# Keeping the residual rows resident in SBUF through both attention layers: arena re-layout, mask double buffer, and removal of the x_mid round trip

A Trainium2 kernel in raw Bass, reviewed for correctness before it was run.

## The reference

~~~python
import numpy as np
import jax
import jax.numpy as jnp
def _softmax(x, axis=-1):
    return jax.nn.softmax(x, axis=axis)
def _gelu(x):
    return jax.nn.gelu(x, approximate=True)
def _silu(x):
    return jax.nn.silu(x)
def _sigmoid(x):
    return jax.nn.sigmoid(x)
def _layernorm(x, axis=-1, eps=1e-05):
    m = jnp.mean(x, axis=axis, keepdims=True)
    v = jnp.var(x, axis=axis, keepdims=True)
    return (x - m) / jnp.sqrt(v + eps)
def _scatter_add(tgt, idx, src, axis=0):
    return tgt.at[idx].add(src)
def _segment_sum(src, seg, n):
    return jax.ops.segment_sum(src, seg, n)
kernel_name = 'mk_adj_preln_d2_adj_r2_c309c0'
def setup_inputs(seed: int=0):
    np.random.seed(seed)
    _w = jnp.asarray
    def _rec_inputs():
        import jax
        import jax.numpy as jnp
        _gk = jax.random.key(seed)
        x = -0.000929 + 1 * jax.random.normal(jax.random.fold_in(_gk, 1), (8192, 128), jnp.float32)
        _a = jax.random.bernoulli(jax.random.fold_in(_gk, 2), 0.000976562, (8192, 8192))
        adj = _a.astype(jnp.int32)
        return (x, adj)
    x, adj = _rec_inputs()
    def _L0_gnn_setup():
        import jax, jax.numpy as jnp
        import numpy as np
        N = 4096
        IN_F = 128
        N_HID = 64
        OUT_F = 128
        NEG = -9000000000000000.0
        def _xavier(key, shape, gain=1.414):
            fan_in, fan_out = shape
            a = gain * np.sqrt(6.0 / (fan_in + fan_out))
            return jax.random.uniform(key, shape, jnp.float32, -a, a)
        key = jax.random.key(seed)
        k_h, k_adj, k_ws, k_wt, k_wc = jax.random.split(key, 5)
        h = jax.random.normal(k_h, (N, IN_F), dtype=jnp.float32)
        adj = jax.random.randint(k_adj, (N, N), 0, 2, dtype=jnp.int32)
        Ws = _xavier(k_ws, (IN_F, N_HID))
        Wt = _xavier(k_wt, (IN_F, N_HID))
        Wc = _xavier(k_wc, (IN_F, OUT_F))
        return {'h': h, 'adj': adj, 'Ws': Ws, 'Wt': Wt, 'Wc': Wc}
    _L0_gnn_all = _L0_gnn_setup()
    _L0_gnn_in = {k: v for k, v in _L0_gnn_all.items() if k in ('Ws', 'Wt', 'Wc')}
    del _L0_gnn_all
    def _L1_gnn_setup():
        import jax, jax.numpy as jnp
        import numpy as np
        N = 4096
        IN_F = 128
        OUT_F = 128
        ALPHA = 0.2
        NEG_INF = -9000000000000000.0
        key = jax.random.key(seed)
        k1, k2, k3, k4 = jax.random.split(key, 4)
        h = jax.random.normal(k1, (N, IN_F), dtype=jnp.float32)
        adj = jax.random.randint(k2, (N, N), 0, 2, dtype=jnp.int32)
        W = jax.random.normal(k3, (IN_F, OUT_F), dtype=jnp.float32) * (1.0 / np.sqrt(IN_F))
        limit = 1.414 * np.sqrt(6.0 / (2 * OUT_F + 1))
        a = jax.random.uniform(k4, (2 * OUT_F, 1), dtype=jnp.float32, minval=-limit, maxval=limit)
        return {'h': h, 'adj': adj, 'W': W, 'a': a}
    _L1_gnn_all = _L1_gnn_setup()
    _L1_gnn_in = {k: v for k, v in _L1_gnn_all.items() if k in ('W', 'a')}
    del _L1_gnn_all
    return {'x': x, 'adj': adj, 'L0_gnn_Ws': _L0_gnn_in['Ws'], 'L0_gnn_Wt': _L0_gnn_in['Wt'], 'L0_gnn_Wc': _L0_gnn_in['Wc'], 'L1_gnn_W': _L1_gnn_in['W'], 'L1_gnn_a': _L1_gnn_in['a']}
def reference(x, adj, L0_gnn_Ws, L0_gnn_Wt, L0_gnn_Wc, L1_gnn_W, L1_gnn_a):
    import jax
    import jax.numpy as jnp
    def _L0_gnn_ref(h, adj, Ws, Wt, Wc):
        import jax, jax.numpy as jnp
        import numpy as np
        N = 4096
        IN_F = 128
        N_HID = 64
        OUT_F = 128
        NEG = -9000000000000000.0
        def _xavier(key, shape, gain=1.414):
            fan_in, fan_out = shape
            a = gain * np.sqrt(6.0 / (fan_in + fan_out))
            return jax.random.uniform(key, shape, jnp.float32, -a, a)
        Whs = h @ Ws
        Wht = h @ Wt
        e = jnp.einsum('nh,mh->nm', Whs, Wht)
        z = jnp.where(adj > 0, e, jnp.asarray(NEG, e.dtype))
        alpha = jax.nn.softmax(z, axis=-1)
        Whc = h @ Wc
        h_prime = alpha @ Whc
        return h_prime
    def _L1_gnn_ref(h, adj, W, a):
        import jax, jax.numpy as jnp
        import numpy as np
        N = 4096
        IN_F = 128
        OUT_F = 128
        ALPHA = 0.2
        NEG_INF = -9000000000000000.0
        Wh = h @ W
        a1 = a[:OUT_F, 0]
        a2 = a[OUT_F:, 0]
        s1 = Wh @ a1
        s2 = Wh @ a2
        e = jax.nn.leaky_relu(s1[:, None] + s2[None, :], negative_slope=ALPHA)
        masked = jnp.where(adj > 0, e, NEG_INF)
        attention = jax.nn.softmax(masked, axis=1)
        h_prime = attention @ Wh
        return jax.nn.elu(h_prime)
    h = jnp.maximum(_layernorm(x, axis=-1), 0.0)
    x = x + _L0_gnn_ref(h, adj, L0_gnn_Ws, L0_gnn_Wt, L0_gnn_Wc)
    h = jnp.maximum(_layernorm(x, axis=-1), 0.0)
    x = x + _L1_gnn_ref(h, adj, L1_gnn_W, L1_gnn_a)
    return x
_drawn_inputs = setup_inputs
def setup_inputs(seed=0):
    import zlib
    import numpy as np
    out = dict(_drawn_inputs(seed))
    spreads = {}
    factors = {}
    for name, (base, spread) in spreads.items():
        noise = np.random.default_rng([zlib.crc32(name.encode()), seed]).standard_normal(out[name].shape)
        drawn = base * np.exp(spread * noise) if base else spread * noise
        out[name] = jnp.asarray(drawn.astype(out[name].dtype))
    for name, factor in factors.items():
        out[name] = (out[name] * factor).astype(out[name].dtype)
    return out
~~~

## The kernel before

This version passed the check below.

Parts that the change does not touch are left out, as marked.

~~~python
import math
from contextlib import ExitStack
import numpy as np
import concourse.bass as bass
from concourse import mybir
F32 = mybir.dt.float32
F16 = mybir.dt.float16
BF16 = mybir.dt.bfloat16
F8 = mybir.dt.float8e4
I32 = mybir.dt.int32
U32 = mybir.dt.uint32
ALU = mybir.AluOpType
ACT = mybir.ActivationFunctionType
AX_X = mybir.AxisListType.X
P = 128
D = 128
NHID = 64
STEPS = 8
LAG = 10
PRE = 16.0
SCORE = PRE * PRE
OFF = float(2 ** 53)
LOWEST = -3.0e38
FLOOR = -float(2 ** 40)
SLOPE = 0.2
SHIFT = 50.0
UNIT = 2.0 ** -90
NONE = 2.0 ** 84
DEPTH = 30.0
EPS = 1e-5
S2_LIMIT = 4.5
S1_LIMIT = 40.0
W_LIMIT = 4.0
BD = 32.0
VW = D + 1
MASK_LEAD = 2
SLOT = 32
QB = P // SLOT
XW = D + 4
BENT = (6, 7)
TOP_LIMIT = float(2 ** 50)
def gnn_kernel(nc, x, xB, adj, adjB, Ws, Wt, Wc, W1, a1, out, x_mid, sel, sel_pick):
    N = x.shape[0]
    TILES = N // P
    CW = N // STEPS
    MW = 2 * CW
    MCH = N // MW
    GW = 4 * P
    GROUPS = N // GW
    NB = TILES
    SB = NB // QB
    QCH = NB // 4
    assert CW == 2 * GW and TILES == 64 and D == P
    with ExitStack() as ctx:
        def sb(name, shape, dt):
            return ctx.enter_context(nc.sbuf_tensor(name, shape, dt))
        def pb(name, shape, dt):
            return ctx.enter_context(nc.psum_tensor(name, shape, dt))
        def sem(name):
            return ctx.enter_context(nc.semaphore(name))
        arena = sb("arena", [P, 6 * N], F32)
        def part(start, words, dt=F32):
            view = arena[:, start:start + words]
            return view if dt == F32 else view.bitcast(dt)
        ADJ, VALS, KP, QQ, MASK, CC, POSX, VS, PT, K2, MS, END, TOP = (
            0, 8192, 16384, 20480, 28672, 32768, 34816, 36864, 40992, 43040, 44064, 45088, 46080)
        y_rows = part(ADJ, N).rearrange("p (t d) -> p t d", d=D)
        c_vals = part(VALS, 8192, F16).rearrange("p (b v) -> p b v", v=2 * D)
        kp = part(KP, 4096, F16).rearrange("p (b k) -> p b k", k=2 * NHID)
        cq_hi = part(QQ, 4096, F16)
        cq_lo = part(QQ + 4096, 4096, F16)
        MASK_AT = (MASK, MASK + 2048, ADJ + 4096, ADJ + 6144)
        mask_8 = [part(at, 2048, F8).rearrange("p (b n) -> p b n", n=P) for at in MASK_AT]
        mask_u = [part(at, 2048, U32).rearrange("p (b w) -> p b w", w=P // 4) for at in MASK_AT]
        pick = part(CC, 1024, F8).rearrange("p (u b s) -> p u b s", u=2, s=SLOT)
        pick_w = part(CC, 1024, F16).rearrange("p (u n) -> p u n", u=2)
        posx = part(POSX, NB // 2, F16)
        pos_top = part(POSX + NB // 2, NB // 2, F16)
        v_sel = part(VS, 2 * SB * VW).rearrange("p (r s v) -> p r s v", r=2, v=VW)
        p_T = part(PT, 2048)
        k_sel = part(K2, 1024, F16)
        m_sel = part(MS, 1024, F16).rearrange("p (u s w) -> p u s w", u=2, w=P // 2)
        m_sel8 = part(MS, 1024, F8).rearrange("p (r s n) -> p r s n", r=2, n=P)
        assert VS + 2 * SB * VW <= PT and END <= TOP
        ind_raw = part(TOP + 2048, NB)
        row_max = part(TOP + 2048 + NB, NB)
        mx_b = part(TOP + 2304, P)
# ... lines 88 to 90 left out
        tri_f = part(TOP + 2560, P)
        tri = part(TOP + 2688, P // 2, F16)
        off_i = part(TOP + 2752, P // 2, BF16)
        ones_b = part(TOP + 2816, P // 2, BF16)
        slot_i = part(TOP + 2880, SLOT, I32)
        slots = part(TOP + 2912, SLOT // 2, F16)
        ind = part(TOP + 2992, NB // 2, F16)
        wv = part(VALS, NB * XW, F16).rearrange("p (b l v) -> p b l v", l=2, v=XW)
        assert NB * XW <= QQ - VALS
        r_row = part(QQ, N)
        bdv = part(MASK, 2 * 4 * XW).rearrange("p (r i v) -> p r i v", r=2, v=XW)
        ca_rep = part(MASK + 8 * XW, 2 * P).rearrange("p (k n) -> p k n", k=2)
        x1_sel = part(VS, 2 * SB * XW).rearrange("p (r s v) -> p r s v", r=2, v=XW)
        W1A = VS + 2 * SB * XW
        w_raw = [part(at, 2048).rearrange("p (s n) -> p s n", n=P) for at in (W1A, 5120)]
        w_msk = part(W1A + 2048, 4096).rearrange("p (r s n) -> p r s n", r=2, n=P)
        assert W1A + 6144 <= TOP + 2304 and 5120 + 2048 <= VALS
        m_in = part(MASK + 2048, 1024, F16).rearrange("p (r n) -> p r n", r=2)
        m_in8 = part(MASK + 2048, 1024, F8).rearrange("p (r s n) -> p r s n", r=2, n=P)
        tot = part(0, STEPS * VW).rearrange("p (n v) -> p n v", v=VW)
        x8 = part(2048, STEPS * D).rearrange("p (n d) -> p n d", d=D)
        y8 = part(3072, STEPS * D).rearrange("p (n d) -> p n d", d=D)
        e8 = part(4096, STEPS * D).rearrange("p (n d) -> p n d", d=D)
        z = part(0, 2 * N).rearrange("p (b n) -> p b n", b=2)
        adj_sb = part(2 * N, N, I32).rearrange("p (j n) -> p j n", j=MCH)
        off_sb = part(3 * N, N // 4, BF16).rearrange("p (b n) -> p b n", b=4)
        vals = part(3 * N + N // 4, N, F16).rearrange("p (t v) -> p t v", v=2 * D)
        QK = 4 * N + N // 4
        qk = part(QK, 3 * N // 2, F16).rearrange("p (k n) -> p k n", k=3)
        q_hi, q_lo, k_hl = qk[:, 0, :], qk[:, 1, :], qk[:, 2, :]
        s_row = part(QK, N)
        p_hi = part(5 * N + 3 * N // 4, N // 8, F16).rearrange("p (r n) -> p r n", r=4)
        p_lo = part(5 * N + 7 * N // 8, N // 8, F16).rearrange("p (r n) -> p r n", r=4)
        ga_rep = part(QK + N, 2 * P).rearrange("p (k n) -> p k n", k=2)
        x_all = [part(at, N).rearrange("p (t d) -> p t d", d=D) for at in (VS, ADJ, N, N)]
        X_LOADS = (1, None, 2, 3)
        h_sb = [part(at, 2 * GW).rearrange("p (b n) -> p b n", b=2) for at in (TOP, TOP, 0, 0)]
        hT_sb = [part(at + 2 * GW, 2 * GW).rearrange("p (b n) -> p b n", b=2) for at in (TOP, TOP, 0, 0)]
        a_reps = [None, ca_rep, None, ga_rep]
        x_midB = x_mid.rearrange("(p t) d -> p t d", p=P)
        SPANS = [((0, 16), (16, 32), (32, 64)), ((0, 48), (48, 64)), ((0, TILES),), ((0, TILES),)]
        BEFORE = [0, 3, 5, 6]
        EARLY = 2
        PREFIX_AT = (11, 15)
        x_t = sb("x_t", [P, 2, D], F32)
        y_t = sb("y_t", [P, 2, D], F32)
        u_t = sb("u_t", [P, 4, D], F32)
        ident = sb("ident", [P, P], F32)
        w_sb = sb("w_sb", [P, 3, P], F32)
# ... lines 140 to 174 left out
        KV = NHID + D
# ... lines 176 to 222 left out
        mean_ready = sem("mean_ready")
        rows_ready = sem("rows_ready")
        parts_made = sem("parts_made")
        decided = sem("decided")
        compared = sem("compared")
        differ_ready = sem("differ_ready")
        differ_ps = sem("differ_ps")
        decided_redo = sem("decided_redo")
        adj_in = [[sem(f"adj_in{b}_{c}") for c in range(4)] for b in range(2)]
        adj_early = [[sem(f"adj_early{b}_{c}") for c in range(4)] for b in range(2)]
        evac_settled = sem("evac_settled")
        ind_max = sem("ind_max")
        ind_ready = sem("ind_ready")
        pre_ready = sem("pre_ready")
        posx_ready = sem("posx_ready")
        pick_ready = sem("pick_ready")
        pos_kept = sem("pos_kept")
        pick_out = [sem(f"pick_out{b}") for b in range(2)]
        kg_done = sem("kg_done")
        k_evac = sem("k_evac")
        vg_done = sem("vg_done")
        v_evac = sem("v_evac")
        mg_done = sem("mg_done")
        m_evac = sem("m_evac")
        m_out = [sem(f"m_out{b}") for b in range(2)]
        sc_done = sem("sc_done")
        part_max = sem("part_max")
        mx_ready = sem("mx_ready")
        mx_turned = sem("mx_turned")
        top_done = sem("top_done")
        max_done = sem("max_done")
        p_done = sem("p_done")
        pv_done = sem("pv_done")
        inv_done = sem("inv_done")
        y_ready = sem("y_ready")
        x_in = [sem(f"x_in{b}") for b in range(2)]
        y_out = [sem(f"y_out{b}") for b in range(2)]
        m_ld = [sem(f"m_ld{b}") for b in range(2)]
        pick_ld = [sem(f"pick_ld{b}") for b in range(2)]
        xg_done = sem("xg_done")
        xg_evac = sem("xg_evac")
        w_made = sem("w_made")
        bend_done = sem("bend_done")
        act_settled = sem("act_settled")
        w_act = sem("w_act")
        w_ready = sem("w_ready")
        xv_done = sem("xv_done")
        tot_in = sem("tot_in")
        fin0_done = sem("fin0_done")
        fin1_done = sem("fin1_done")
        h8_ready = sem("h8_ready")
        h8_exp = sem("h8_exp")
        x8_in = sem("x8_in")
        elu_part = sem("elu_part")
        y8_ready = sem("y8_ready")
        y8_out = sem("y8_out")
        g_adj_in = [sem(f"g_adj_in{j}") for j in range(MCH)]
        mask_act = sem("mask_act")
        mask_pool = sem("mask_pool")
        g_sc_ready = sem("g_sc_ready")
        masked = sem("masked")
        max_ready = sem("max_ready")
# ... lines 285 to 298 left out
        PREP = TILES // 4
        HALF = STEPS // 2
        BATCHES = [(j, 0, STEPS) for j in range(STEPS - 1)] + [(STEPS - 1, 0, HALF), (STEPS - 1, HALF, STEPS)]
        NGRP = 4
        def wait(eng, s, value):
            if not (isinstance(value, int) and value <= 0):
                eng.wait_ge(s, value)
        def within(t, lo, hi):
            return not isinstance(t, int) or lo <= t < hi
        def tile_sweep(eng, step, fetched=True):
# ... lines 309 to 356 left out
        def _(sp):
            def load_rows(src, mode, quarters=range(4)):
                n = TILES // 4
                for q in quarters:
                    rows = slice(q * n, (q + 1) * n)
                    sp.dma_start(x_all[mode][:, rows, :], src[:, rows, :]).then_inc(xall_in[q], 16)
            def load_weights():
                sp.dma_start(w_sb[:, 0, 0:NHID], Ws).then_inc(w_in, 16)
                sp.dma_start(w_sb[:, 0, NHID:2 * NHID], Ws).then_inc(w_in, 16)
                sp.dma_start(w_sb[:, 1, 0:NHID], Wt).then_inc(w_in, 16)
                sp.dma_start(w_sb[:, 1, NHID:2 * NHID], Wt).then_inc(w_in, 16)
                sp.dma_start(w_sb[:, 2, :], Wc).then_inc(w_in, 16)
                with nc.allow_non_contiguous_dma(reason="256 numbers"):
                    sp.dma_start(a_sb[:, :], a1.rearrange("(k d) o -> d (k o)", k=2)).then_inc(w_in, 16)
            def load_x(t, b):
                sp.dma_start(x_t[:, b, :], x[bass.ts(t, P), :]).then_inc(x_in[b], 16)
            def store_y(t, b):
                sp.wait_ge(y_ready, t + 1)
                sp.dma_start(x_midB[:, bass.ds(t, 1), :].rearrange("p o d -> p (o d)"),
                             y_rows[:, bass.ds(t, 1), :].rearrange("p o d -> p (o d)")).then_inc(y_out[b], 16)
            def store_mask(t, b):
                sp.wait_ge(m_evac, t * 4 + 4)
                sp.dma_start(sel[bass.ds(t, 1), :, :].rearrange("o p n -> p (o n)"),
                             m_sel[:, b, :, :].rearrange("p s w -> p (s w)")).then_inc(m_out[b], 16)
            def store_pick(t, b):
                sp.wait_ge(pick_ready, t + 1)
                sp.dma_start(sel_pick[bass.ds(t, 1), :, :].rearrange("o p n -> p (o n)"), pick_w[:, b, :]
                             ).then_inc(pick_out[b], 16)
            def tile_io(i, b):
                if there(i, 1):
                    store_pick(i - 1, 1 - b)
                if there(i, 2):
                    store_mask(i - 2, b)
                if there(i, 4):
                    store_y(i - 4, b)
                if within(i, 4, TILES + 2):
                    load_x(i - 2, b)
                if isinstance(i, int) and i == 4:
                    sp.wait_ge(mean_ready, 1)
                    sp.dma_start(w_sb[:, 0, :], W1).then_inc(w_in, 16)
            load_rows(xB, 0, (0,))
            load_weights()
            load_rows(xB, 0, (1, 2, 3))
            load_x(0, 0)
            load_x(1, 1)
            tile_sweep(sp, tile_io, fetched=False)
            sp.wait_ge(y_out[0], 16 * (TILES // 2))
            sp.wait_ge(y_out[1], 16 * (TILES // 2))
            sp.wait_ge(m_out[0], 16 * (TILES // 2))
            sp.wait_ge(m_out[1], 16 * (TILES // 2))
            sp.wait_ge(pick_out[0], 16 * (TILES // 2))
            sp.wait_ge(pick_out[1], 16 * (TILES // 2))
            def load_selection(t, b):
                wait(sp, xg_done, t * 6 - 6)
                sp.dma_start(pick_w[:, b, :], sel_pick[bass.ds(t, 1), :, :].rearrange("o p n -> p (o n)")
                             ).then_inc(pick_ld[b], 16)
                wait(sp, w_ready, t * 2 - 2)
                sp.dma_start(m_in[:, b, :], sel[bass.ds(t, 1), :, :].rearrange("o p n -> p (o n)")
                             ).then_inc(m_ld[b], 16)
            for t in range(2):
                load_selection(t, t)
            def selected_keys():
                def batch_io(j, u):
                    if j or u >= 2:
                        load_selection(j * STEPS + u, u % 2)
                    if u == 6:
                        wait(sp, y8_ready, j)
                        sp.dma_start(x8[:, :, :], x_midB[:, bass.ts(j, STEPS), :]).then_inc(x8_in, 16)
                        if not isinstance(j, int) or j:
                            sp.dma_start(out[bass.ts(j - 1, CW), :].rearrange("(n p) d -> p n d", p=P), y8[:, :, :]
                                         ).then_inc(y8_out, 16)
                def last_store():
                    for k in range(2):
                        at = slice(k * HALF, k * HALF + HALF)
                        rows = slice((STEPS - 1) * CW + k * HALF * P, (STEPS - 1) * CW + (k + 1) * HALF * P)
                        sp.wait_ge(y8_ready, STEPS + k)
                        sp.dma_start(out[rows, :].rearrange("(n p) d -> p n d", p=P), y8[:, at, :]
                                     ).then_inc(y8_out, 16)
                    sp.wait_ge(y8_out, 16 * (STEPS + 1))
                batch_sweep(batch_io, last_store)
            def layer_io(layer):
                base = layer * TILES
                src, dst = (x, x_mid) if layer == 0 else (x_mid, out)
                def row_io(t, b, load_adj=True, load_x=True, store=True):
                    tau = t + base
                    if load_adj:
                        for j in range(MCH):
                            wait(sp, mask_act, tau * MCH + (j + 1 - MCH))
                            wait(sp, mask_pool, tau * MCH + (j + 1 - MCH))
                            sp.dma_start(adj_sb[:, j, :],
                                         adj[bass.ts(t, P), j * MW:(j + 1) * MW]).then_inc(g_adj_in[j], 16)
                    wait(sp, g_y_ready, tau - 2)
                    if load_x:
                        sp.dma_start(x_t[:, 1 - b, :], src[bass.ts(t - 1, P), :]).then_inc(g_x_in[1 - b], 16)
                    if store:
                        sp.dma_start(dst[bass.ts(t - 3, P), :], y_t[:, 1 - b, :]).then_inc(g_y_out[1 - b], 16)
                row_io(0, 0, load_x=False, store=False)
                row_io(1, 1, store=False)
# ... lines 455 to 474 left out
        def _(pool):
            nc.gpsimd.memset(ident[:, :], 0.0).then_inc(ident0, 1)
            pool.wait_ge(ident0, 1)
            nc.gpsimd.affine_select(out=ident[:, :], in_=ident[:, :], compare_op=ALU.not_equal, fill=1.0,
                                    base=0, pattern=[[-1, P]], channel_multiplier=1).then_inc(ident_ready, 1)
            nc.gpsimd.memset(tri_f[:, :], 1.0).then_inc(tri0, 1)
            pool.wait_ge(tri0, 1)
            nc.gpsimd.affine_select(out=tri_f[:, :], in_=tri_f[:, :], compare_op=ALU.is_ge, fill=0.0,
                                    base=0, pattern=[[1, P]], channel_multiplier=-1).then_inc(const_pool, 1)
# ... lines 484 to 486 left out
            def make_h(G, b, mode):
                tiles = range(G * NGRP + 2, G * NGRP + NGRP)
                for k, (lo, hi) in enumerate(SPANS[mode]):
                    if lo <= tiles[0] < hi:
                        pool.wait_ge(rstd_ready, BEFORE[mode] + k + 1)
                if mode == 0:
                    pool.wait_ge(xall_in[G // 4], 16)
                else:
                    pool.wait_ge(y_ready, (G + 1) * NGRP)
                wait(pool, hT_ps_ready, mode * PREP + G - 1)
                for i, tile in enumerate(tiles):
                    last = nc.gpsimd.tensor_scalar(h_sb[mode][:, b, (2 + i) * P:(3 + i) * P], x_all[mode][:, tile, :],
                                                   rstd[:, 2, tile:tile + 1], rstd[:, 3, tile:tile + 1],
                                                   ALU.mult, ALU.add)
                last.then_inc(h_pool, 1)
            def load_chunk(t, c):
                if t >= 4:
                    last = t - 2 if t >= 6 else t - 4
                    pool.wait_ge(mg_done, last * 4 + (c + 1))
                landed = adj_early if 2 <= t < 4 else adj_in
                pool.dma_start(mask_8[t if t < 4 else t % 2][:, c * QCH:(c + 1) * QCH, :], adjB[t, c, :, :, :]
                               ).then_inc(landed[t % 2][c], 16)
            pool.wait_ge(xall_in[3], 16)
            for c in range(4):
                load_chunk(0, c)
            for G in range(PREP):
                make_h(G, G % 2, 0)
                if G < 12:
                    load_chunk(1 + G // 4, G % 4)
            for t in range(4, TILES):
                for c in range(4):
                    load_chunk(t, c)
            for G in range(PREP):
                make_h(G, G % 2, 1)
            def mask(tau, m):
                pool.wait_ge(g_adj_in[m // 2], 16 * (tau + 1))
                wait(pool, masked, tau * STEPS + (m - 3))
                pool.sem_inc(pool_settled, 1)
                nc.gpsimd.tensor_scalar(off_sb[:, m % 4, :], adj_sb[:, m // 2, CW:2 * CW], 0.0, OFF,
                                        ALU.is_le, ALU.mult).then_inc(mask_pool, 1)
            def masks(layer):
# ... lines 528 to 537 left out
        def _(pe):
# ... lines 539 to 584 left out
            def prepare(mode):
# ... lines 586 to 590 left out
                for b in range(2):
                    if mode == 1 and b == 1:
                        pe.wait_ge(y_ready, TILES)
                    project(b, b, base, mode)
                    transpose_h(b + 2, b, mode)
# ... lines 596 to 625 left out
                            last = nc.tensor.matmul(vg_ps[j * SLOT:(j + 1) * SLOT, s * D:(s + 1) * D],
                                                    pick[:, b, k, :], c_vals[:, k, l * D:(l + 1) * D],
                                                    start=(l == 0), stop=(l == 1), skip_group_check=True)
                last.then_inc(vg_done, 1)
            def pick_mask(t, b, q):
                if q == 0:
                    pe.wait_ge(pick_ready, t + 1)
                wait(pe, m_evac, t * 4 + q)
                settle()
                mask = mask_8[t if isinstance(t, int) and t < 4 else b]
                for s in range(4):
                    for j in range(QB):
                        k = (q * 4 + s) * QB + j
                        last = nc.tensor.matmul(mg_ps[j * SLOT:(j + 1) * SLOT, s * P:(s + 1) * P],
                                                pick[:, b, k, :], mask[:, k, :],
                                                start=True, stop=True, skip_group_check=True)
                last.then_inc(mg_done, 1)
            def scores(t, b, q):
                pe.wait_ge(k_evac, t * 4 + (q + 1))
# ... lines 645 to 657 left out
            def turn_maximum(t):
                pe.wait_ge(mx_ready, t + 1)
                wait(pe, y_ready, t - 1)
                nc.tensor.transpose(mx_ps, mx_b[:, :], ident[:, :]).then_inc(mx_turned, 1)
            def weigh(t, b, g):
                pe.wait_ge(p_done, t * 2 + (g // 2 + 1))
                pe.wait_ge(v_evac, t * 4 + (g + 1))
                if g == 0:
                    wait(pe, y_ready, t)
                    pe.wait_ge(top_done, min(t + 2, TILES) if isinstance(t, int) else t + 2)
                    nc.tensor.matmul(pv_ps, ones_b[:, :], mean_rows[0], start=True, stop=False, skip_group_check=True)
                for k in range(4):
# ... lines 670 to 839 left out
        def _(act):
# ... lines 841 to 859 left out
            def copy_hT(G, b, base):
# ... lines 861 to 863 left out
                nc.scalar.activation(hT_sb[mode][:, b, :], tr_ps[:, b, :] if mode else ctr_ps[b], ACT.Relu,
                                     accum_out=h_sums[:, mode, bass.ds(G, 1)]).then_inc(hT_ready, 1)
            def high_parts(G, b, base, mode):
                act.wait_ge(proj_ready, G + base + 1)
# ... lines 868 to 887 left out
            def rows(G, mode):
# ... lines 889 to 893 left out
                else:
                    act.wait_ge(y_ready, (G + 1) * NGRP)
                make_h(G, G % 2, mode)
            def second_preparation():
# ... lines 898 to 963 left out
            def take_mask(t, b, q):
                act.wait_ge(mg_done, t * 4 + (q + 1))
                if q == 0:
                    wait(act, m_out[b], (t - b) * 8)
# ... lines 968 to 1004 left out
            def take_rows(t, b, g):
                act.wait_ge(xg_done, t * 6 + (g + 1))
                n = min(3, SB - 3 * g)
                nc.scalar.activation(x1_sel[:, b, 3 * g:3 * g + n, :].rearrange("p s v -> p (s v)"),
                                     xg_ps[g % 3][:, 0:n * XW], ACT.Copy).then_inc(xg_evac, 1)
            for g in range(6):
                take_rows(0, 0, g)
            def bend(t, b, h):
# ... lines 1013 to 1026 left out
                last.then_inc(w_act, 1)
            def take_sum(t, b, u, batch):
                act.wait_ge(xv_done, t * 2 + 2)
                if u == 0:
                    wait(act, h8_ready, batch)
                nc.scalar.activation(tot[:, u, :], xv_ps[b], ACT.Copy).then_inc(tot_in, 1)
            def exp_h(j):
                at = slice(*BATCHES[j][1:])
                act.wait_ge(h8_ready, j + 1)
                nc.scalar.activation(e8[:, at, :], y8[:, at, :], ACT.Exp).then_inc(h8_exp, 1)
            def selected_keys():
                def step(j, u):
# ... lines 1039 to 1054 left out
                batch_sweep(step, last)
            def mask(tau, m):
                act.wait_ge(g_adj_in[m // 2], 16 * (tau + 1))
                wait(act, masked, tau * STEPS + (m - 3))
# ... lines 1059 to 1116 left out
        def _(dve):
# ... lines 1118 to 1131 left out
            def row_moments(mode, tile):
                nc.vector.bn_stats(stat[:, tile, :], x_all[mode][:, tile, :]).then_inc(moments, 1)
            def all_moments(mode, q):
                quarter = TILES // 4
# ... lines 1136 to 1143 left out
            def variances(mode, k):
                lo, hi = SPANS[mode][k]
                at = slice(lo, hi)
                dve.wait_ge(moments, TILES * mode + hi)
                link(nc.vector.tensor_tensor(rstd[:, 0, at], stat[:, at, 1], stat[:, at, 4], ALU.subtract))
                nc.vector.tensor_tensor(mean2[:, at], stat[:, at, 1], stat[:, at, 4], ALU.add)
# ... lines 1150 to 1152 left out
                link(nc.vector.scalar_tensor_tensor(rstd[:, 1, at], rstd[:, 1, at], 1.0 / D, rstd[:, 2, at],
                                                    ALU.mult, ALU.add))
                nc.vector.tensor_scalar(rstd[:, 1, at], rstd[:, 1, at], EPS, None, ALU.add).then_inc(var_ready, 1)
            def scales(mode, k):
                at = slice(*SPANS[mode][k])
# ... lines 1158 to 1227 left out
                    if more:
                        copy_hT(G + 2, b, mode)
                for b in range(2):
                    group(b, b, True)
                group_sweep(dve, mode, lambda G, b: group(G, b, True))
                group(PREP - 2, 0, False)
                group(PREP - 1, 1, False)
            def indicate(t, b, h):
                for c in (2 * h, 2 * h + 1):
                    if isinstance(t, int) and t < 4:
                        dve.wait_ge((adj_in if t < 2 else adj_early)[b][c], 16)
                    else:
                        dve.wait_ge(adj_in[b][c], (t - b) * 8)
                at = slice(2 * h * QCH, (2 * h + 2) * QCH)
                mask = mask_u[t if isinstance(t, int) and t < 4 else b]
                nc.vector.reduce_max(ind_raw[:, at], mask[:, at, :], AX_X).then_inc(ind_max, 1)
                if h == 1:
                    dve.wait_ge(ind_max, t * 2 + 2)
                    nc.vector.tensor_scalar(ind[:, :], ind_raw, 0.0, None, ALU.is_gt).then_inc(ind_ready, 1)
            def place(t, src):
                dve.wait_ge(pre_ready, t + 1)
                dve.wait_ge(ind_ready, t + 1)
                wait(dve, pos_kept, t)
                nc.vector.tensor_tensor(posx, src, ind, ALU.mult).then_inc(posx_ready, 1)
            def make_pick(t, b):
# ... lines 1253 to 1260 left out
                wait(dve, pos_kept, t)
                nc.vector.tensor_tensor(pos_top, pos_top, posx, ALU.max).then_inc(pos_kept, 1)
            def part_maximum(t, h):
                dve.wait_ge(sc_done, t * 4 + (2 * h + 2))
# ... lines 1265 to 1271 left out
            def maximum(t):
                dve.wait_ge(mx_turned, t + 1)
                nc.vector.reduce_max(row_max[:, bass.ds(t, 1)], mx_ps, AX_X).then_inc(top_done, 1)
                dve.wait_ge(top_done, t + 1)
                wait(dve, p_done, t * 2)
                nc.vector.tensor_scalar(neg_max[:, 0:1], row_max[:, bass.ds(t, 1)], -1.0 / SCORE, SHIFT, ALU.mult, ALU.add
                                        ).then_inc(max_done, 1)
            def denominator(t):
                dve.wait_ge(pv_done, t * 4 + 4)
                settle()
                nc.vector.reciprocal(invs[:, bass.ds(t, 1)], pv_ps[:, D:VW]).then_inc(inv_done, 1)
            def finish(t, b):
                dve.wait_ge(inv_done, t + 1)
                dve.wait_ge(x_in[b], (t - b) * 8 + 16)
                own = y_rows[:, bass.ds(t, 1), :].rearrange("p o d -> p (o d)")
                nc.vector.scalar_tensor_tensor(own, pv_ps[:, 0:D], invs[:, bass.ds(t, 1)], x_t[:, b, :],
                                               ALU.mult, ALU.add).then_inc(y_ready, 1)
                dve.wait_ge(y_ready, t + 1)
                nc.vector.bn_stats(stat[:, bass.ds(t, 1), :].rearrange("p o f -> p (o f)"), own
                                   ).then_inc(moments, 1)
            def tile_step(i, b):
                e, a, c, d = i - 1, i - 2, i - 3, i - 4
                if isinstance(i, int) and i < EARLY:
                    return
                if there(i, 3):
                    spread_maximum(c)
                if within(i, EARLY + 1, TILES + 1):
                    indicate(e, 1 - b, 1)
                if there(i, 3):
# ... lines 1301 to 1307 left out
                if isinstance(i, int) and i == TILES + 2:
                    dve.wait_ge(mg_done, TILES * 4)
                    turn_weights(0, mg_ps)
                    variances(1, 0)
# ... lines 1312 to 1377 left out
            def mean_parts(rows, left, done):
# ... lines 1379 to 1386 left out
                nc.vector.memset(rows[64:96, D:VW], 0.0)
                nc.vector.memset(rows[0:32, D:VW], UNIT).then_inc(rows_ready, 1)
            def turn_weights(k, src):
                dve.wait_ge(w_in, 96 + 112 * k)
# ... lines 1391 to 1462 left out
            def finish_a(j):
                batch, lo, hi = BATCHES[j]
                at = slice(lo, hi)
                dve.wait_ge(tot_in, batch * STEPS + hi)
                nc.vector.tensor_scalar(no_edge[:, 1, batch * STEPS + lo:batch * STEPS + hi], tot[:, at, D],
                                        1.0 / NONE, None, ALU.is_le).then_inc(fin0_done, 1)
                wait(dve, h8_ready, j)
                nc.vector.reciprocal(fin[:, 2, at], tot[:, at, D]).then_inc(fin1_done, 1)
                wait(dve, y8_out, batch * 16)
                dve.wait_ge(fin1_done, j + 1)
                nc.vector.tensor_tensor(y8[:, at, :], tot[:, at, 0:D],
                                        fin[:, 2, at].unsqueeze(2).to_broadcast([P, hi - lo, D]),
                                        ALU.mult).then_inc(h8_ready, 1)
            def above_zero(j):
                batch, lo, hi = BATCHES[j]
                at = slice(lo, hi)
                dve.wait_ge(h8_ready, j + 1)
                dve.wait_ge(x8_in, batch * 16 + 16)
                nc.vector.scalar_tensor_tensor(x8[:, at, :], y8[:, at, :], 0.0, x8[:, at, :], ALU.max, ALU.add
                                               ).then_inc(elu_part, 1)
            def below_zero(j):
                at = slice(*BATCHES[j][1:])
                dve.wait_ge(h8_exp, j + 1)
                nc.vector.tensor_scalar(e8[:, at, :], e8[:, at, :], 1.0, -1.0, ALU.min, ALU.add).then_inc(elu_part, 1)
            def finish_b(j):
                at = slice(*BATCHES[j][1:])
                dve.wait_ge(elu_part, j * 2 + 2)
                nc.vector.tensor_tensor(y8[:, at, :], x8[:, at, :], e8[:, at, :], ALU.add).then_inc(y8_ready, 1)
            def selected_keys():
                mean_parts(mean_rows[1], mean_v[:, 1, :], chain_rows)
                def step(j, u):
                    weights(j * STEPS + u, u % 2)
                    if not isinstance(j, int) or j:
                        if u == 0:
                            finish_a(j - 1)
                        if u == 2:
                            above_zero(j - 1)
# ... lines 1500 to 1509 left out
                def last():
# ... lines 1511 to 1514 left out
                    finish_b(STEPS)
                    dve.wait_ge(y8_ready, STEPS + 1)
                    dve.wait_ge(differ_ps, 1)
                    nc.vector.tensor_scalar(redo[:, :], ps[:, 6, 0:1], 0.0, None, ALU.is_gt
                                            ).then_inc(decided_redo, 1)
                batch_sweep(step, last)
            def layer_steps(layer):
# ... lines 1522 to 1541 left out
                def row_finish(t, b):
# ... lines 1543 to 1549 left out
                    if layer == 0:
# ... lines 1551 to 1554 left out
                        nc.vector.scalar_tensor_tensor(y_t[:, b, :], hi, inv[:, 1:2], u_t[:, 0, :],
                                                       ALU.mult, ALU.add).then_inc(g_y_ready, 1)
                    else:
                        chained(t, off + 2, nc.vector.tensor_scalar(u_t[:, 0, :], lo, inv[:, 1:2], None, ALU.mult))
# ... lines 1559 to 1561 left out
                def elu(t, b):
# ... lines 1563 to 1570 left out
                    nc.vector.scalar_tensor_tensor(y_t[:, b, :], u_t[:, 3, :], -1.0, u_t[:, 0, :],
                                                   ALU.add, ALU.add).then_inc(g_y_ready, 1)
                def step(t, b, c):
                    tau = t + base
# ... lines 1575 to 1579 left out
                    for i in range(2):
# ... lines 1581 to 1587 left out
                        if i == 0 and within(t, 0, TILES):
# ... lines 1589 to 1595 left out
                            else:
# ... lines 1597 to 1600 left out
                                nc.vector.scalar_tensor_tensor(given, s_row[:, at], s1_cur[:, b, 0:1], given,
                                                               ALU.add, ALU.max).then_inc(leaky_done, 1)
                                dve.wait_ge(leaky_done, t * STEPS + (c + 1))
                            settle()
# ... lines 1605 to 1645 left out
_INS = ["x", "xB", "adj", "adjB", "L0_gnn_Ws", "L0_gnn_Wt", "L0_gnn_Wc", "L1_gnn_W", "L1_gnn_a"]
# ... lines 1647 to 1649 left out
def kernel(**inputs):
# ... lines 1651 to 1656 left out
    for name in _INS:
# ... lines 1658 to 1665 left out
        args.append(nc.dram_tensor(f"in_{name}", a.shape, _mybir.dt.from_np(a.dtype), kind="ExternalInput").ap())
    shape = inputs["x"].shape
    out = nc.dram_tensor("out_x", shape, _mybir.dt.float32, kind="ExternalOutput").ap()
    x_mid = nc.dram_tensor("x_mid", shape, _mybir.dt.float32, kind="Internal").ap()
    sel = nc.dram_tensor("sel", (shape[0] // P, P, 1024), _mybir.dt.float16, kind="Internal").ap()
    sel_pick = nc.dram_tensor("sel_pick", (shape[0] // P, P, 1024), _mybir.dt.float16, kind="Internal").ap()
# ... lines 1672 to 1675 left out
~~~

## The change

The change loads `xB` straight into the region that becomes `y_rows`, so layer 0 adds its result to x in place and layer 1 takes its residual from the same rows. This removes the per-tile `load_x` and `store_y` transfers, the `x8` reload and their semaphores. The two extra early mask buffers that shared this region are dropped, so mask tiles simply alternate between two buffers. Layer 1's scratch (`tot`, `y8`, `e8`, the second `w_raw`) moves into space that is free or dead after layer 0.

~~~diff
--- before.py
+++ after.py
@@ -68,9 +68,9 @@
         c_vals = part(VALS, 8192, F16).rearrange("p (b v) -> p b v", v=2 * D)
         kp = part(KP, 4096, F16).rearrange("p (b k) -> p b k", k=2 * NHID)
         cq_hi = part(QQ, 4096, F16)
         cq_lo = part(QQ + 4096, 4096, F16)
-        MASK_AT = (MASK, MASK + 2048, ADJ + 4096, ADJ + 6144)
+        MASK_AT = (MASK, MASK + 2048)
         mask_8 = [part(at, 2048, F8).rearrange("p (b n) -> p b n", n=P) for at in MASK_AT]
         mask_u = [part(at, 2048, U32).rearrange("p (b w) -> p b w", w=P // 4) for at in MASK_AT]
         pick = part(CC, 1024, F8).rearrange("p (u b s) -> p u b s", u=2, s=SLOT)
         pick_w = part(CC, 1024, F16).rearrange("p (u n) -> p u n", u=2)
@@ -101,17 +101,17 @@
         bdv = part(MASK, 2 * 4 * XW).rearrange("p (r i v) -> p r i v", r=2, v=XW)
         ca_rep = part(MASK + 8 * XW, 2 * P).rearrange("p (k n) -> p k n", k=2)
         x1_sel = part(VS, 2 * SB * XW).rearrange("p (r s v) -> p r s v", r=2, v=XW)
         W1A = VS + 2 * SB * XW
-        w_raw = [part(at, 2048).rearrange("p (s n) -> p s n", n=P) for at in (W1A, 5120)]
+        w_raw = [part(at, 2048).rearrange("p (s n) -> p s n", n=P) for at in (W1A, VALS + NB * XW)]
         w_msk = part(W1A + 2048, 4096).rearrange("p (r s n) -> p r s n", r=2, n=P)
-        assert W1A + 6144 <= TOP + 2304 and 5120 + 2048 <= VALS
+        E8 = VALS + NB * XW + 2048
+        assert W1A + 6144 <= TOP + 2304 and E8 + STEPS * D <= QQ
         m_in = part(MASK + 2048, 1024, F16).rearrange("p (r n) -> p r n", r=2)
         m_in8 = part(MASK + 2048, 1024, F8).rearrange("p (r s n) -> p r s n", r=2, n=P)
-        tot = part(0, STEPS * VW).rearrange("p (n v) -> p n v", v=VW)
-        x8 = part(2048, STEPS * D).rearrange("p (n d) -> p n d", d=D)
-        y8 = part(3072, STEPS * D).rearrange("p (n d) -> p n d", d=D)
-        e8 = part(4096, STEPS * D).rearrange("p (n d) -> p n d", d=D)
+        tot = part(POSX + NB, STEPS * VW).rearrange("p (n v) -> p n v", v=VW)
+        y8 = part(CC + 1024, STEPS * D).rearrange("p (n d) -> p n d", d=D)
+        e8 = part(E8, STEPS * D).rearrange("p (n d) -> p n d", d=D)
         z = part(0, 2 * N).rearrange("p (b n) -> p b n", b=2)
         adj_sb = part(2 * N, N, I32).rearrange("p (j n) -> p j n", j=MCH)
         off_sb = part(3 * N, N // 4, BF16).rearrange("p (b n) -> p b n", b=4)
         vals = part(3 * N + N // 4, N, F16).rearrange("p (t v) -> p t v", v=2 * D)
@@ -121,14 +121,13 @@
         s_row = part(QK, N)
         p_hi = part(5 * N + 3 * N // 4, N // 8, F16).rearrange("p (r n) -> p r n", r=4)
         p_lo = part(5 * N + 7 * N // 8, N // 8, F16).rearrange("p (r n) -> p r n", r=4)
         ga_rep = part(QK + N, 2 * P).rearrange("p (k n) -> p k n", k=2)
-        x_all = [part(at, N).rearrange("p (t d) -> p t d", d=D) for at in (VS, ADJ, N, N)]
+        x_all = [part(at, N).rearrange("p (t d) -> p t d", d=D) for at in (ADJ, ADJ, N, N)]
         X_LOADS = (1, None, 2, 3)
         h_sb = [part(at, 2 * GW).rearrange("p (b n) -> p b n", b=2) for at in (TOP, TOP, 0, 0)]
         hT_sb = [part(at + 2 * GW, 2 * GW).rearrange("p (b n) -> p b n", b=2) for at in (TOP, TOP, 0, 0)]
         a_reps = [None, ca_rep, None, ga_rep]
-        x_midB = x_mid.rearrange("(p t) d -> p t d", p=P)
         SPANS = [((0, 16), (16, 32), (32, 64)), ((0, 48), (48, 64)), ((0, TILES),), ((0, TILES),)]
         BEFORE = [0, 3, 5, 6]
         EARLY = 2
         PREFIX_AT = (11, 15)
@@ -228,9 +227,8 @@
         differ_ready = sem("differ_ready")
         differ_ps = sem("differ_ps")
         decided_redo = sem("decided_redo")
         adj_in = [[sem(f"adj_in{b}_{c}") for c in range(4)] for b in range(2)]
-        adj_early = [[sem(f"adj_early{b}_{c}") for c in range(4)] for b in range(2)]
         evac_settled = sem("evac_settled")
         ind_max = sem("ind_max")
         ind_ready = sem("ind_ready")
         pre_ready = sem("pre_ready")
@@ -254,10 +252,8 @@
         p_done = sem("p_done")
         pv_done = sem("pv_done")
         inv_done = sem("inv_done")
         y_ready = sem("y_ready")
-        x_in = [sem(f"x_in{b}") for b in range(2)]
-        y_out = [sem(f"y_out{b}") for b in range(2)]
         m_ld = [sem(f"m_ld{b}") for b in range(2)]
         pick_ld = [sem(f"pick_ld{b}") for b in range(2)]
         xg_done = sem("xg_done")
         xg_evac = sem("xg_evac")
@@ -271,9 +267,8 @@
         fin0_done = sem("fin0_done")
         fin1_done = sem("fin1_done")
         h8_ready = sem("h8_ready")
         h8_exp = sem("h8_exp")
-        x8_in = sem("x8_in")
         elu_part = sem("elu_part")
         y8_ready = sem("y8_ready")
         y8_out = sem("y8_out")
         g_adj_in = [sem(f"g_adj_in{j}") for j in range(MCH)]
@@ -367,14 +362,8 @@
                 sp.dma_start(w_sb[:, 1, NHID:2 * NHID], Wt).then_inc(w_in, 16)
                 sp.dma_start(w_sb[:, 2, :], Wc).then_inc(w_in, 16)
                 with nc.allow_non_contiguous_dma(reason="256 numbers"):
                     sp.dma_start(a_sb[:, :], a1.rearrange("(k d) o -> d (k o)", k=2)).then_inc(w_in, 16)
-            def load_x(t, b):
-                sp.dma_start(x_t[:, b, :], x[bass.ts(t, P), :]).then_inc(x_in[b], 16)
-            def store_y(t, b):
-                sp.wait_ge(y_ready, t + 1)
-                sp.dma_start(x_midB[:, bass.ds(t, 1), :].rearrange("p o d -> p (o d)"),
-                             y_rows[:, bass.ds(t, 1), :].rearrange("p o d -> p (o d)")).then_inc(y_out[b], 16)
             def store_mask(t, b):
                 sp.wait_ge(m_evac, t * 4 + 4)
                 sp.dma_start(sel[bass.ds(t, 1), :, :].rearrange("o p n -> p (o n)"),
                              m_sel[:, b, :, :].rearrange("p s w -> p (s w)")).then_inc(m_out[b], 16)
@@ -386,23 +375,15 @@
                 if there(i, 1):
                     store_pick(i - 1, 1 - b)
                 if there(i, 2):
                     store_mask(i - 2, b)
-                if there(i, 4):
-                    store_y(i - 4, b)
-                if within(i, 4, TILES + 2):
-                    load_x(i - 2, b)
                 if isinstance(i, int) and i == 4:
                     sp.wait_ge(mean_ready, 1)
                     sp.dma_start(w_sb[:, 0, :], W1).then_inc(w_in, 16)
             load_rows(xB, 0, (0,))
             load_weights()
             load_rows(xB, 0, (1, 2, 3))
-            load_x(0, 0)
-            load_x(1, 1)
             tile_sweep(sp, tile_io, fetched=False)
-            sp.wait_ge(y_out[0], 16 * (TILES // 2))
-            sp.wait_ge(y_out[1], 16 * (TILES // 2))
             sp.wait_ge(m_out[0], 16 * (TILES // 2))
             sp.wait_ge(m_out[1], 16 * (TILES // 2))
             sp.wait_ge(pick_out[0], 16 * (TILES // 2))
             sp.wait_ge(pick_out[1], 16 * (TILES // 2))
@@ -418,14 +399,12 @@
             def selected_keys():
                 def batch_io(j, u):
                     if j or u >= 2:
                         load_selection(j * STEPS + u, u % 2)
-                    if u == 6:
-                        wait(sp, y8_ready, j)
-                        sp.dma_start(x8[:, :, :], x_midB[:, bass.ts(j, STEPS), :]).then_inc(x8_in, 16)
-                        if not isinstance(j, int) or j:
-                            sp.dma_start(out[bass.ts(j - 1, CW), :].rearrange("(n p) d -> p n d", p=P), y8[:, :, :]
-                                         ).then_inc(y8_out, 16)
+                    if u == 6 and j:
+                        sp.wait_ge(y8_ready, j)
+                        sp.dma_start(out[bass.ts(j - 1, CW), :].rearrange("(n p) d -> p n d", p=P), y8[:, :, :]
+                                     ).then_inc(y8_out, 16)
                 def last_store():
                     for k in range(2):
                         at = slice(k * HALF, k * HALF + HALF)
                         rows = slice((STEPS - 1) * CW + k * HALF * P, (STEPS - 1) * CW + (k + 1) * HALF * P)
@@ -499,22 +478,20 @@
                                                    rstd[:, 2, tile:tile + 1], rstd[:, 3, tile:tile + 1],
                                                    ALU.mult, ALU.add)
                 last.then_inc(h_pool, 1)
             def load_chunk(t, c):
-                if t >= 4:
-                    last = t - 2 if t >= 6 else t - 4
-                    pool.wait_ge(mg_done, last * 4 + (c + 1))
-                landed = adj_early if 2 <= t < 4 else adj_in
-                pool.dma_start(mask_8[t if t < 4 else t % 2][:, c * QCH:(c + 1) * QCH, :], adjB[t, c, :, :, :]
-                               ).then_inc(landed[t % 2][c], 16)
+                if t >= 2:
+                    pool.wait_ge(mg_done, (t - 2) * 4 + (c + 1))
+                pool.dma_start(mask_8[t % 2][:, c * QCH:(c + 1) * QCH, :], adjB[t, c, :, :, :]
+                               ).then_inc(adj_in[t % 2][c], 16)
             pool.wait_ge(xall_in[3], 16)
             for c in range(4):
                 load_chunk(0, c)
             for G in range(PREP):
                 make_h(G, G % 2, 0)
-                if G < 12:
-                    load_chunk(1 + G // 4, G % 4)
-            for t in range(4, TILES):
+                if G < 4:
+                    load_chunk(1, G)
+            for t in range(2, TILES):
                 for c in range(4):
                     load_chunk(t, c)
             for G in range(PREP):
                 make_h(G, G % 2, 1)
@@ -631,9 +608,9 @@
                 if q == 0:
                     pe.wait_ge(pick_ready, t + 1)
                 wait(pe, m_evac, t * 4 + q)
                 settle()
-                mask = mask_8[t if isinstance(t, int) and t < 4 else b]
+                mask = mask_8[b]
                 for s in range(4):
                     for j in range(QB):
                         k = (q * 4 + s) * QB + j
                         last = nc.tensor.matmul(mg_ps[j * SLOT:(j + 1) * SLOT, s * P:(s + 1) * P],
@@ -1233,14 +1210,11 @@
                 group(PREP - 2, 0, False)
                 group(PREP - 1, 1, False)
             def indicate(t, b, h):
                 for c in (2 * h, 2 * h + 1):
-                    if isinstance(t, int) and t < 4:
-                        dve.wait_ge((adj_in if t < 2 else adj_early)[b][c], 16)
-                    else:
-                        dve.wait_ge(adj_in[b][c], (t - b) * 8)
+                    dve.wait_ge(adj_in[b][c], (t - b) * 8 + 16)
                 at = slice(2 * h * QCH, (2 * h + 2) * QCH)
-                mask = mask_u[t if isinstance(t, int) and t < 4 else b]
+                mask = mask_u[b]
                 nc.vector.reduce_max(ind_raw[:, at], mask[:, at, :], AX_X).then_inc(ind_max, 1)
                 if h == 1:
                     dve.wait_ge(ind_max, t * 2 + 2)
                     nc.vector.tensor_scalar(ind[:, :], ind_raw, 0.0, None, ALU.is_gt).then_inc(ind_ready, 1)
@@ -1281,11 +1255,10 @@
                 settle()
                 nc.vector.reciprocal(invs[:, bass.ds(t, 1)], pv_ps[:, D:VW]).then_inc(inv_done, 1)
             def finish(t, b):
                 dve.wait_ge(inv_done, t + 1)
-                dve.wait_ge(x_in[b], (t - b) * 8 + 16)
                 own = y_rows[:, bass.ds(t, 1), :].rearrange("p o d -> p (o d)")
-                nc.vector.scalar_tensor_tensor(own, pv_ps[:, 0:D], invs[:, bass.ds(t, 1)], x_t[:, b, :],
+                nc.vector.scalar_tensor_tensor(own, pv_ps[:, 0:D], invs[:, bass.ds(t, 1)], own,
                                                ALU.mult, ALU.add).then_inc(y_ready, 1)
                 dve.wait_ge(y_ready, t + 1)
                 nc.vector.bn_stats(stat[:, bass.ds(t, 1), :].rearrange("p o f -> p (o f)"), own
                                    ).then_inc(moments, 1)
@@ -1476,19 +1449,21 @@
             def above_zero(j):
                 batch, lo, hi = BATCHES[j]
                 at = slice(lo, hi)
                 dve.wait_ge(h8_ready, j + 1)
-                dve.wait_ge(x8_in, batch * 16 + 16)
-                nc.vector.scalar_tensor_tensor(x8[:, at, :], y8[:, at, :], 0.0, x8[:, at, :], ALU.max, ALU.add
+                rows = y_rows[:, batch * STEPS + lo:batch * STEPS + hi, :]
+                nc.vector.scalar_tensor_tensor(rows, y8[:, at, :], 0.0, rows, ALU.max, ALU.add
                                                ).then_inc(elu_part, 1)
             def below_zero(j):
                 at = slice(*BATCHES[j][1:])
                 dve.wait_ge(h8_exp, j + 1)
                 nc.vector.tensor_scalar(e8[:, at, :], e8[:, at, :], 1.0, -1.0, ALU.min, ALU.add).then_inc(elu_part, 1)
             def finish_b(j):
-                at = slice(*BATCHES[j][1:])
+                batch, lo, hi = BATCHES[j]
+                at = slice(lo, hi)
+                rows = y_rows[:, batch * STEPS + lo:batch * STEPS + hi, :]
                 dve.wait_ge(elu_part, j * 2 + 2)
-                nc.vector.tensor_tensor(y8[:, at, :], x8[:, at, :], e8[:, at, :], ALU.add).then_inc(y8_ready, 1)
+                nc.vector.tensor_tensor(y8[:, at, :], rows, e8[:, at, :], ALU.add).then_inc(y8_ready, 1)
             def selected_keys():
                 mean_parts(mean_rows[1], mean_v[:, 1, :], chain_rows)
                 def step(j, u):
                     weights(j * STEPS + u, u % 2)
~~~

## The check

The check is the build for the chip, then a run in the instruction-level simulator with its race detector on. The run must end, and the outputs must be finite and agree with the reference within bounds. The ways it can end:

A. it passes
B. a data race: two accesses to the same memory (SBUF, PSUM or DRAM) that nothing orders, a PSUM bank conflict among them
C. a semaphore race: a wait that different increments can meet, or an increment or clear that is not ordered with a wait and can change what the wait sees
D. deadlock or hang: instructions wait on each other for ever, whether the build finds the cycle, the simulator stops, or the run times out
E. NaN or inf turns up in an output or on the way
F. wrong values: finite, but they differ from the reference by more than the check allows
G. a read of memory that was never written or still holds another tile's data, or an access out of bounds
H. the build refuses the kernel: no space, an operand or instruction that the hardware rules do not allow, or a check of the builder such as low-precision accumulation
I. the chip stops the program with an error

## The review, before the run

**SP handoff from layer 0 to layer 1 (least trusted).** The old code waited on `y_out`, `m_out` and `pick_out` before `for t in range(2): load_selection(t, t)`. The `y_out` waits looked like DRAM ordering for `x_mid`. They also implied `y_ready` = 64, so every layer-0 gather on PE had ended.

Now only `m_out` and `pick_out` remain. In `load_selection`, `wait(sp, xg_done, t * 6 - 6)` gives -6 and 0 for t = 0 and 1, so both waits are skipped.
- The DMA into `pick_w[:, 1, :]` overwrites `pick[:, 1]`, which is tile 63's pick.
- Its readers are the key gather, the value gather (`pick[:, b, k, :], c_vals[...]`) and `pick_mask`.
- SP's chain is `m_out` ← `m_evac` 256 ← `mg_done` 256. This covers only PE work up to `pick_mask(63, b, 3)`.
- `pick_out` proves only that the DMA reading pick has ended. It says nothing about PE.

If any tile-63 value or key gather follows the last mask gather in PE order, nothing orders that read against the DMA write. The PE step itself is hidden. `pick_mask` carries its own `if q == 0: pe.wait_ge(pick_ready, t + 1)`, which suggests it is the first consumer of a pick. The values are needed only by `weigh`. Buffer 0 (tile 62) is safe because `pick_mask(63)` follows it.

**m_in load.** It lands on mask buffer 1, whose last readers are `indicate(63)` and `pick_mask(63)`. Both precede `mg_done` 256. Safe.

**Arena arithmetic.**
- `wv` spans 8192..16640, `w_raw[1]` 16640..18688 and `e8` 18688..19712, below QQ = 20480. `w_raw[1]` and `e8` reuse `kp`, whose last gather precedes tile 63's `pv_done`.
- `y8` is 33792..34816, after the 1024-word pick and ending at POSX.
- `tot` is 34880..35912, after `pos_top` and below VS = 36864.
- Both asserts hold. No visible view overlaps.

**y_rows in place.** `finish` reads and writes the same access pattern elementwise. The mode-0 readers of `x_all[0]` (Pool, ACT, DVE statistics) reach PE through `h_pool`, `hT_ready` and the like before any `pv_done`. The mode-1 readers precede `xv_done`, hence `tot_in` and `above_zero`. Safe.

**Layout.** Both layers apply the same picks to key block k, and layer 1's keys are `y_rows[p, k]`, row k·128+p. So `xB[p, t]` must be x row t·128+p, which matches the removed `x_t` load. The store uses `(n p) d -> p n d`, so tile batch·8+n matches `rows`.

**Mask semaphores.** `adj_in[b][c]` gains 16 per tile of parity b. The waits `(t - b) * 8 + 16` give 16, 16, 32, 32 and end at 512. A refill for t waits `mg_done` (t-2)·4+c+1. That follows `pick_ready(t-2)` and so both `indicate` reads. Chunk c is the 16 blocks that `pick_mask` q = c reads.

**Deadlock.** Tiles 2 and 3 now wait on masks 0 and 1, the same t-2 dependence already used from t = 6. Only tiles 0 and 1 have special early treatment (`EARLY = 2`, two `PREFIX_AT` entries), and their loads do not wait. Unlikely.

**W1 load at i == 4.** It loses an earlier `y_ready` wait, but `mean_ready` and `m_evac` for tile 2 follow the mode-0 projections on PE. Safe.

**y8 reuse.** Seven stores plus two last ones match `16 * (STEPS + 1)`. `finish_a` still waits `y8_out` at batch·16. The `u == 6 and j` guard is sound, since `BATCHES[j]` already forces integers.

**Uninitialised reads.** VS no longer inherits x data. The visible consumers write their full extent first, and `tot`, `y8` and `e8` are written before use.

**Numerics.** The residual values are unchanged fp32.

Chances: A 40, B 47, C 2, D 4, E 1, F 2, G 2, H 2, I 0.

Forecast: B.

## The result

The version failed with a data race.

~~~text
RaceCondition: Single-core race (core 0)
WRITE(arena) without proper synchronization with prior op READ(arena) which is PE instruction #19822, but this WRITE is only synchronized with PE instructions through #19800. The current op is SDMA packets on HWDGE queue of SP (qSPDynamicHW) engines 0,1,2,3,4,5,6,7,8,9,10,11,12,13,14,15 (#141 on engine 0).
Prior Instruction I-4608 :  PE Matmult out=[dt.float32@ps_set+2560:[[4096, 32], [1, 128]]] in=[dt.float16@arena_set+16512:[[98304, 128], [1, 128]], dt.float8e4@arena_set+133120:[[196608, 128], [1, 32]]] start_tensor_calc=False stop_tensor_calc=True tile_size=(128, 32) tile_position=(0, 0) 
Current Instruction I-143 :  SP DMACopy out=[dt.float16@arena_set+66560:[[98304, 128], [1, 1024]]] in=[dt.float16@sel_pick_set+131072:[[1024, 128], [1, 1024]]] queue=qSPDynamicHW mode=Copy oob_is_err=True cce_op=AluOpType.bypass single_packet=False ant_dge_precooked=True  update:S[pick_ld1]+=16
~~~

## The repair

A later version passed the same check. Against the failing version:

~~~diff
--- before.py
+++ after.py
@@ -377,18 +377,19 @@
                 if there(i, 2):
                     store_mask(i - 2, b)
                 if isinstance(i, int) and i == 4:
                     sp.wait_ge(mean_ready, 1)
                     sp.dma_start(w_sb[:, 0, :], W1).then_inc(w_in, 16)
             load_rows(xB, 0, (0,))
             load_weights()
             load_rows(xB, 0, (1, 2, 3))
             tile_sweep(sp, tile_io, fetched=False)
+            sp.wait_ge(vg_done, TILES * 4)
             sp.wait_ge(m_out[0], 16 * (TILES // 2))
             sp.wait_ge(m_out[1], 16 * (TILES // 2))
             sp.wait_ge(pick_out[0], 16 * (TILES // 2))
             sp.wait_ge(pick_out[1], 16 * (TILES // 2))
             def load_selection(t, b):
                 wait(sp, xg_done, t * 6 - 6)
                 sp.dma_start(pick_w[:, b, :], sel_pick[bass.ds(t, 1), :, :].rearrange("o p n -> p (o n)")
                              ).then_inc(pick_ld[b], 16)
                 wait(sp, w_ready, t * 2 - 2)
~~~

## Why

The fault is the removal from the SP queue of `store_y`, with its `sp.wait_ge(y_ready, t + 1)`, and of the waits after the sweep, `sp.wait_ge(y_out[0], 16 * (TILES // 2))` and the same wait on `y_out[1]`. They served stores to `x_mid`, but they also protected the `pick` buffers.

**The two accesses.** An arena row holds 98304 fp16 elements, or 196608 fp8 elements.
- The writer's destination is fp16 offset 66560. CC = 32768 words is fp16 offset 65536, so this is 1024 past it: `pick_w[:, 1, :]`.
- Its source is offset 131072 = 1 · 128 · 1024 in `sel_pick`, which is tile 1. It updates `pick_ld1`. This is the DMA in `load_selection(1, 1)`.
- The reader's fp8 operand is at 133120 = 131072 + 2048, which is `pick[:, 1, 0, :]`. Its fp16 operand is at 16512 = 16384 + 128, which is `c_vals[:, 0, D:2 * D]`.
- That is the value gather at block k = 0, l = 1. `stop_tensor_calc=True` agrees with `stop=(l == 1)`.

`pick_w` and `pick` are two dtype views of the same words at `CC`.

**Which tile reads.** The message gives no tile number. SP reaches this DMA only after `m_out[1]` has counted 16 · 32 = 512, so tile 63's mask store has ended and its pick was long since in buffer 1. The reader is therefore taken to be tile 63's value gather; this is an inference.

**Why nothing orders them.** One wait of the call stands before its pick DMA, and the call for t = 0 comes before it on SP with two more.
- `wait(sp, xg_done, t * 6 - 6)` is 0 for t = 1, and `wait` skips values at or below zero.
- For t = 0, `t * 6 - 6` and the value in `wait(sp, w_ready, t * 2 - 2)` are negative, so both waits are skipped too.

What remains after the sweep is a pair of semaphores.
- `pick_out` counts DMA reads of the pick and says nothing of the PE reads of that pick.
- `m_out` comes from `store_mask`, which waits `m_evac` up to 63 · 4 + 4 = 256. That rests on `mg_done`, so it covers PE through tile 63's last mask gather.

The reported value gather is a later PE instruction: #19822, against coverage through #19800.

**Why the older version passed.** `store_y(63)` waited `y_ready` 64. That came from `finish(63)`, after `pv_done` for tile 63. `weigh` waits `v_evac` for each group, which rests on the value gathers. SP ran `store_y(63)` before the selection loads, so its `y_ready` wait, and the `y_out` waits after it, covered the value gathers' reads of both pick buffers.

**The repair.** One line is added before the selection loads: `sp.wait_ge(vg_done, TILES * 4)`. `vg_done` rises on the last matmul of each value-gather group. The per-tile stride of 4 in `pe.wait_ge(v_evac, t * 4 + (g + 1))` agrees with 256 as the count for all 64 tiles. The wait sits on the engine that issues the overwriting DMA and names completion of the reading instructions, so it cures the race and does not merely silence the check. No other line differs, and the later version passed.

**Not settled.** The log does not say which instruction #19800 is, nor why the l = 1 read was reported rather than the l = 0 read of the same bytes. The place of the key gathers in PE order is not printed; the passing repair shows only that they are ordered too.

## On a chip

It could do harm: the architecture page of the Trainium skill says that engines run in parallel and are ordered only by semaphores, so the DMA may replace tile 63's selection with tile 1's while the value gather still reads it, giving silently wrong values for tile 63's queries. Whether the overlap happens in practice depends on timing that no run shown measures.

## The review in hindsight

The forecast was right, and it named the buffer, the call and, as one of two candidates, the reader. The deciding step was to ask what the removed `y_out` waits had implied beyond `x_mid`, and then to evaluate `t * 6 - 6` as -6 and 0. It then followed `m_out` back to `mg_done` 256 and saw that a value gather later than that would stay uncovered.

One step was looser. "Buffer 0 (tile 62) is safe because `pick_mask(63)` follows it" needs tile 62's value gather to stand before tile 63's last mask gather on PE, and no printed line gives that order. The result agrees with it, since SP issues the buffer 0 load first and the report names buffer 1. The review gave the same PE-order question for tile 63 its proper doubt and could have done so here.

## What to carry to other kernels

When a change removes a store or load together with its semaphore waits, those ahead of it included, list everything that the waits implied through their whole chains, not only the tensor they name. For every buffer refilled after that point, find remaining waits that cover its last reader on each engine and DMA queue. In a prologue, put the first trip numbers into each guard, because a guard that evaluates to zero or less orders nothing. A DMA-out completion shows that the DMA finished reading a buffer; by itself it shows nothing about an engine that reads the same buffer.
